# A change to a kernel

A Trainium2 kernel in raw Bass. Each change is traced through the code before it is run; then its result is given, and at the end why.

## The inputs

From the reference program:

~~~python
kernel_name = 'mk_macaron_d1_jaxref_r8_c119d0'
~~~

The reference program's inputs, by name, type and shape:

~~~text
L0_attn_hidden_states: float32 [4, 512, 256]
L0_attn_wq_a: float32 [256, 64]
L0_attn_q_a_norm_w: float32 [64]
L0_attn_wq_b: float32 [64, 2048]
L0_attn_wkv_a: float32 [256, 128]
L0_attn_kv_a_norm_w: float32 [64]
L0_attn_wkv_b: float32 [64, 2048]
L0_attn_wo: float32 [1024, 256]
L0_ffn_gate_kernel: float32 [256, 8]
L0_ffn_w0_kernel: float32 [8, 256, 512]
L0_ffn_w1_kernel: float32 [8, 256, 512]
L0_ffn_wo_kernel: float32 [8, 512, 256]
~~~

## The kernel

This version passes the check below. Parts that the changes do not touch are left out, as marked.

~~~python
import math
from contextlib import ExitStack, contextmanager
import numpy as np
import concourse.bass as bass
from concourse import mybir
F32 = mybir.dt.float32
F32R = mybir.dt.float32r
I32 = mybir.dt.int32
U32 = mybir.dt.uint32
ALU = mybir.AluOpType
ACT = mybir.ActivationFunctionType
AX = mybir.AxisListType
P = 128
B, S, D = 4, 512, 256
T = B * S
NT = T // P
GT = S // P
NG = NT // GT
KC = D // P
E, TOPK, MLP = 8, 2, 512
MC = MLP // P
REGION = T + P
TILES = (T * TOPK + E * (P - 1)) // P
SPARE = TILES - T * TOPK // P
ROW = D + 2
SKIP = 1 << 20
WEXP = 2 * KC * MLP + MC * D
WPIECE = WEXP // 3
NH, HD, ROPE = 16, 64, 64
HALF = ROPE // 2
PAIRS = NH // 2
SCALE = (HD + ROPE) ** -0.5
NPAIR = B * PAIRS
LN_EPS, RMS_EPS = 1e-5, 1e-6
# ... lines 35 to 41 left out
    low, high = max(math.floor(corr(fast)), 0), min(math.ceil(corr(slow)), ROPE - 1)
    if low == high:
        high = high + 0.001
# ... lines 45 to 49 left out
C_ID, C_UP, C_ONE = 0, P, 2 * P
C_IOTA = 3 * P
C_BASE = C_IOTA + E
C_J = C_BASE + E
C_STEP = C_J + TILES
C_HALF = C_STEP + NT
C_KCOS = C_HALF + NT
C_KSIN = C_KCOS + GT * HALF
C_COS = C_KSIN + GT * HALF
C_SIN = C_COS + S
C_ALL = C_SIN + S
def constants():
# ... lines 62 to 73 left out
    c[:, C_COS:C_SIN] = np.tile(cos.T, (4, 1))
    c[:, C_SIN:C_ALL] = np.tile(sin.T, (4, 1))
# ... lines 76 to 78 left out
    def __init__(self, eng, sem):
        self.eng, self.sem, self.done, self.it = eng, sem, 0, 0
        self.per = 0
    @contextmanager
    def loop(self, i, times, per):
        start = self.done
        self.it, self.per = i, per
        yield
        assert self.done - start == per, (self.done - start, per)
        self.it, self.per, self.done = 0, 0, start + times * per
    def step(self, ins):
        ins.then_inc(self.sem, 1)
        self.done += 1
    def settle(self):
        self.eng.wait_ge(self.sem, self.it * self.per + self.done)
def build(nc, x_in, wq_a, qn_w, wq_b, wkv_a, kvn_w, wkv_b, wo, gate, w0, w1, wout, const, ids_in, out):
    xs = nc.dram_tensor("rows_by_expert", [E * REGION + SPARE * P, ROW], F32, kind="Internal").ap()
    xd = nc.dram_tensor("x_after_moe", [T, D], F32, kind="Internal").ap()
    invd = nc.dram_tensor("inverse_sums", [NPAIR, 2 * S], F32, kind="Internal").ap()
    atd = nc.dram_tensor("attended_transposed", [B * PAIRS * P, S], F32, kind="Internal").ap()
    ctx = ExitStack()
    with ctx:
        def sb(name, shape, dt=F32):
            return ctx.enter_context(nc.sbuf_tensor(name, shape, dt))
        def sem(name):
            return ctx.enter_context(nc.semaphore(name))
        def sems(name, n):
            return [sem(f"{name}{k}") for k in range(n)]
        bank = [ctx.enter_context(nc.psum_tensor(f"bank{k}", [P, 512], F32)) for k in range(8)]
# ... lines 108 to 119 left out
        zrow = sb("empty_rows", [P, ROW])
# ... lines 121 to 134 left out
        def area(at, shape, parts=P):
            n = int(np.prod(shape))
            v = shared[0:parts, at:at + n]
            names = "abcd"[:len(shape)]
            return v.rearrange(f"p ({' '.join(names)}) -> p {' '.join(names)}", **dict(zip(names, shape)))
        def split_area(t, at, shape):
            n = int(np.prod(shape))
            names = "abcd"[:len(shape)]
            return t[:, at:at + n].rearrange(f"p ({' '.join(names)}) -> p {' '.join(names)}", **dict(zip(names, shape)))
# ... lines 144 to 222 left out
        raw, rawl, inv, att = ([area((5 + 2 * n + k) * S, [S]) for k in range(2)] for n in range(4))
        invT = area(13 * S, [P], 8)
        vcur = [split_area(split, par * 2 * GT * 3 * HD, [2, GT, 3 * HD]) for par in range(2)]
        o = 4 * GT * 3 * HD
        qh, ql = ([[split_area(split, o + (4 * k + 2 * par + hh) * S, [S]) for hh in range(2)] for par in range(2)]
                  for k in range(2))
# ... lines 229 to 237 left out
               area(o, [KC, S])]
        attl = [area(o + 1024 + k * PAIRS * S, [PAIRS, S]) for k in range(2)]
        const_in, x_in_sem = sem("const_in"), sems("x_group_in", NG)
        attw_in, xd_copied, spare_zeroed = sem("attw_in"), sem("xd_copied"), sem("spare_zeroed")
        zrow_ready = sem("zrow_ready")
        own_v, own_a, own_p = sem("own_v"), sem("own_a"), sem("own_p")
        veps_ready, rstd_ready = sems("veps_ready", 3), sems("rstd_ready", 3)
# ... lines 245 to 251 left out
        carry_ready, counts_psum, tables_ready, tails_zeroed = sems("carry_ready", 2), sems("counts_psum", 2), sems("tables_ready", 2), sems("tails_zeroed", 2)
# ... lines 253 to 268 left out
        wc_high, wc_low_due, wcur_ready = (sem(f"query_weights_{k}") for k in ("high", "low_due", "ready"))
        qa_psum, qb_psum, qz_psum = sem("qa_psum"), sem("qb_psum"), sem("qz_psum")
        ropeA_sb, ropeB_sb, rope_ready = sem("ropeA_sb"), sem("ropeB_sb"), sem("rope_ready")
        qz_high, qz_low, rope_high, rope_low = sem("qz_high"), sem("qz_low"), sem("rope_high"), sem("rope_low")
        v_filled, vcur_ready = sem("v_filled"), sem("values_ready")
        s_psum, max_ready, exp_ready = sem("s_psum"), sem("max_ready"), sem("exp_ready")
        pT_psum, pT_high, pT_low = sem("pT_psum"), sem("pT_high"), sem("pT_low")
        o_psum, raw_sb, raw_added = sem("o_psum"), sem("raw_sb"), sem("raw_added")
        pinv_ready, invT_psum, invT_sb, inv_stored = sem("pinv_ready"), sem("invT_psum"), sem("invT_sb"), sem("inv_stored")
        inv_in = sems("inv_in", 2)
        att_ready, att_stored = sem("att_ready"), sems("att_stored", 2)
        attl_in = sems("attl_in", 2)
        wo_psum, x2_ready, out_stored = sem("wo_psum"), sem("x2_ready"), sems("out_stored", 2)
        block = ctx.enter_context(nc.Block())
        def expert_steps(eng, step):
            step(0, 0)
            for k in (1, 2, 3):
                step(0, k)
            with eng.Fori(1, TILES // 3 - 1) as i:
                for k in (1, 2, 3):
                    step(i, k)
            for k in (1, 2):
                step(TILES // 3 - 1, k)
        def is_first(i, k):
            return isinstance(i, int) and (i, k) == (0, 0)
        def is_last(i, k):
            return isinstance(i, int) and 3 * i + k == TILES - 1
        @block.sync
        def _(sp):
# ... lines 298 to 300 left out
            for g in range(NG):
                sp.dma_start(xall[:, g * GT:(g + 1) * GT, :],
                             x_in[g].rearrange("(t p) d -> p t d", p=P)).then_inc(x_in_sem[g], 16)
            sp.dma_start(wproj[:, :, 0:2 * HD], wkv_a.rearrange("(c p) n -> p c n", p=P)).then_inc(attw_in, 16)
            sp.dma_start(wproj[:, :, 2 * HD:3 * HD], wq_a.rearrange("(c p) n -> p c n", p=P)).then_inc(attw_in, 16)
            sp.dma_start(norm_w[0:HD, 1:2], kvn_w.rearrange("(p a) -> p a", a=1)).then_inc(attw_in, 16)
# ... lines 307 to 309 left out
            sp.dma_start(stage_kv, wkv_b).then_inc(attw_in, 16)
            sp.dma_start(stage_o, wo.rearrange("(h v) n -> v h n", v=HD)).then_inc(attw_in, 16)
            def load_expert(f, e):
                to = wraw[:, bass.ds(e % 2, 1), :].rearrange("p a n -> p (a n)")
                for at, w, chunks, n in ((0, w0, KC, MLP), (KC * MLP, w1, KC, MLP), (2 * KC * MLP, wout, MC, D)):
                    sp.dma_start(to[:, at:at + chunks * n].rearrange("p (c n) -> p c n", c=chunks),
                                 w[bass.ds(e, 1)].rearrange("a (c p) n -> p (a c) n", p=P)).then_inc(w_in[f], 16)
            load_expert(0, 0)
            load_expert(0, 1)
            sp.dma_start(xd, x_in.rearrange("b s d -> (b s) d")).then_inc(xd_copied, 16)
            sp.wait_ge(zrow_ready, 2)
            for k in range(SPARE):
                at = E * REGION + k * P
                sp.dma_start(xs[at:at + P, :], zrow[:, :]).then_inc(spare_zeroed, 16)
            def moe(f):
                sp.wait_ge(tables_ready[f], 1)
                for e in range(E):
                    n = sp.value_load(cnt_i[0:1, e:e + 1], min_val=0, max_val=T)
                    sp.dma_start(xs[bass.ds(n + e * REGION, P), :], zrow[:, :]).then_inc(tails_zeroed[f], 16)
                if f == 0:
                    sp.wait_ge(spare_zeroed, 16 * SPARE)
                sp.wait_ge(tails_zeroed[f], 16 * E)
                for u in range(2):
                    sp.wait_ge(scattered[f][u], 16 * GT * TOPK * NG // 2)
                sp.wait_ge(wlo_ready[f], 3)
                sp.wait_ge(w_in[f], 2 * 48)
                load_expert(f, 2)
                def load_rows(t, v, again):
                    at = sp.value_load(row_tab[0:1, bass.ds(t, 1)], min_val=0, max_val=E * REGION + (SPARE - 1) * P)
                    if again:
                        sp.wait_ge(tag_sb[f], t - 2)
                    sp.dma_start(xslot[v], xs[bass.ds(at, P), :]).then_inc(slots_in[f][v], 16)
                load_rows(0, 0, False)
                load_rows(1, 1, False)
                def step(i, k):
                    t = i * 3 + k
                    if not isinstance(i, int) or t < TILES - 2:
                        load_rows(t + 2, (k + 2) % 3, not isinstance(i, int) or t > 0)
                    if is_first(i, k):
                        return
                    e = sp.value_load(load_tab[0:1, bass.ds(t, 1)], min_val=0, max_val=E - 2)
                    with sp.If(e > 0):
                        sp.wait_ge(wlo_ready[f], e * 3)
                        sp.wait_ge(w_in[f], e * 48 + 48)
                        load_expert(f, e + 1)
                expert_steps(sp, step)
                for v in range(3):
                    sp.wait_ge(added[f][v], 16 * TILES // 3)
# ... lines 358 to 363 left out
            def store(p, par, ready):
                at = sp.snap(p * P) if not isinstance(p, int) else p * P
                sp.wait_ge(att_ready, ready)
                sp.dma_start(atd[bass.ds(at, P), :], att[par]).then_inc(att_stored[par], 16)
# ... lines 368 to 402 left out
        def _(pool):
# ... lines 404 to 406 left out
            def root(n, at, count):
                nc.gpsimd.tensor_tensor(rstd[:, bass.ds(at, count)], veps[:, bass.ds(at, count)],
                                        minus_half[:, 0:count], ALU.pow).then_inc(rstd_ready[n], 1)
# ... lines 410 to 451 left out
            def load_weights(p, used):
                a = p % PAIRS if isinstance(p, int) else pool.snap(p % PAIRS)
                src = wpair[:, bass.ds(a, 1), :, :].rearrange("p a s n -> p (a s) n")
                if used is not None:
                    pool.wait_ge(qz_psum, used)
                nc.gpsimd.tensor_copy(wch, src).then_inc(wc_high, 1)
                pool.wait_ge(wc_high, p + 1)
                pool.sem_inc(wc_low_due, 1)
                nc.gpsimd.tensor_tensor(wcl, src, wch.bitcast(F32), ALU.subtract).then_inc(wcur_ready, 1)
            def load_values(p, par, used):
                if used is not None:
                    pool.wait_ge(o_psum, used)
                high, low = (src[:, bass.ds(p // PAIRS, 1), :, :] for src in (vh, vl))
                for k in range(2):
                    nc.gpsimd.tensor_copy(vcur[par][:, k, :, HD:2 * HD], high.rearrange("p a t n -> p (a t) n"))
                for at in (0, 2 * HD):
                    last = nc.gpsimd.tensor_copy(vcur[par][:, 0, :, at:at + HD], low.rearrange("p a t n -> p (a t) n"))
                last.then_inc(vcur_ready, 1)
            def rope_sum(p, last_used):
                if last_used:
                    pool.wait_ge(rope_low, p * 2)
                pool.wait_ge(ropeB_sb, p + 1)
                nc.gpsimd.tensor_tensor(rope, ropeA, ropeB, ALU.add).then_inc(rope_ready, 1)
            def rope_lower(p, par):
                pool.wait_ge(rope_high, p + 1)
                for hh in range(2):
                    rows_ = slice(hh * HD, (hh + 1) * HD)
                    if hh == 1:
                        pool.wait_ge(rope_low, p * 2 + 1)
                    nc.gpsimd.tensor_tensor(ql[par][hh][rows_], rope[rows_], qh[par][hh][rows_].bitcast(F32),
                                            ALU.subtract).then_inc(rope_low, 1)
                pool.wait_ge(rope_low, p * 2 + 2)
            def add_lower(p, par):
                pool.wait_ge(raw_sb, p * 2 + 2)
                nc.gpsimd.tensor_tensor(raw[par], raw[par], rawl[par], ALU.add).then_inc(raw_added, 1)
            def multiply(p, par, fills, stored):
                if stored is not None:
                    pool.wait_ge(att_stored[par], stored)
                pool.wait_ge(inv_in[par], fills * 32)
                pool.wait_ge(raw_added, p + 1)
                nc.gpsimd.tensor_tensor(att[par], raw[par], inv[par], ALU.mult).then_inc(att_ready, 1)
            pool.wait_ge(folded_w, 2)
            pool.wait_ge(wa_ready, 1)
# ... lines 495 to 503 left out
            load_weights(1, 1)
            rope_sum(0, False)
            rope_lower(0, 0)
            def pair(p, par, fills, stored, last=False):
                if not last:
                    rope_sum(p + 1, True)
                if fills is not None:
                    multiply(p - 2, par, fills, stored)
                if not last:
                    rope_lower(p + 1, 1 - par)
                    load_weights(p + 2, p + 2)
                    load_values(p + 1, 1 - par, None if p_is(p, 0) else p * 4)
                if not p_is(p, 0):
                    add_lower(p - 1, 1 - par)
            def p_is(p, n):
                return isinstance(p, int) and p == n
            pair(0, 0, None, None)
            pair(1, 1, None, None)
            pair(2, 0, 1, None)
            pair(3, 1, 1, None)
            pair(4, 0, 2, 16)
            with pool.Fori(0, NPAIR // 2 - 3) as i:
                for v in range(2):
                    pair(i * 2 + 5 + v, 1 - v, i + 2 + v, (i + 1 + v) * 16)
            pair(NPAIR - 1, 1, NPAIR // 2 - 1, (NPAIR // 2 - 2) * 16, last=True)
            multiply(NPAIR - 2, 0, NPAIR // 2, (NPAIR // 2 - 1) * 16)
            add_lower(NPAIR - 1, 1)
            multiply(NPAIR - 1, 1, NPAIR // 2, (NPAIR // 2 - 1) * 16)
# ... lines 532 to 543 left out
        def _(act):
# ... lines 545 to 552 left out
            def route(f, i, u):
                g = i * 2 + u
                xn_out(2 * f, g, u, xTr[f], logits_psum[f], True)
                act.wait_ge(diff_ready[f], g + 1)
                nc.scalar.activation(e2, diff, ACT.Exp).then_inc(e2_ready[f], 1)
# ... lines 558 to 578 left out
            def split_high(f, e, piece):
                par = e % 2
                nc.scalar.copy(whi[:, bass.ds(par * WEXP + piece * WPIECE, WPIECE)],
                               wraw[:, bass.ds(par, 1), piece * WPIECE:(piece + 1) * WPIECE]
                               .rearrange("p a n -> p (a n)")).then_inc(whi_ready[f], 1)
            def moe(f):
                def xt_high(t, v):
                    act.wait_ge(xt_psum[f], t + 1)
                    nc.scalar.copy(xTh[:, v, :, :].rearrange("p c n -> p (c n)"), bank[0][:, 0:D]).then_inc(xth_sb[f], 1)
                def it_high(t):
                    act.wait_ge(it_psum[f], t + 1)
                    nc.scalar.copy(interTh[:, :, :].rearrange("p c n -> p (c n)"), bank[6][:, :]).then_inc(ith_sb[f], 1)
                def step(i, k):
                    t = i * 3 + k
                    if is_first(i, k):
                        xt_high(0, 0)
                    else:
                        e = act.value_load(split_tab[0:1, bass.ds(t, 1)], min_val=0, max_val=E - 1)
                        it_high(t - 1)
                        with act.If(e > 0):
                            act.wait_ge(w_in[f], e * 48 + 48)
                            split_high(f, e, 0)
                    act.wait_ge(h0_psum[f], t + 1)
                    nc.scalar.activation(gated, bank[4][:, :], ACT.Silu).then_inc(silu_ready[f], 1)
                    if not is_last(i, k):
                        xt_high(t + 1, (k + 1) % 3)
                    if not is_first(i, k):
                        with act.If(e > 0):
                            split_high(f, e, 1)
                            act.wait_ge(y_psum[f], t)
                            split_high(f, e, 2)
                for e in range(2):
                    act.wait_ge(w_in[f], 48 * 2)
                    for piece in range(3):
                        split_high(f, e, piece)
                act.wait_ge(tables_ready[f], 1)
                expert_steps(act, step)
                it_high(TILES - 1)
# ... lines 617 to 628 left out
            def exp(s, k, par, first):
                act.wait_ge(max_ready, s + 1)
                if not first:
                    act.wait_ge(pT_psum, s - 1)
                nc.scalar.activation(prob[k % 2], bank[k % 4][:, :], ACT.Exp,
                                     bias=negmax[:, k % 8:k % 8 + 1],
                                     accum_out=psum[par][:, k % 8:k % 8 + 1]).then_inc(exp_ready, 1)
            def high_probs(p, k, first):
                act.wait_ge(pT_psum, p * 8 + k + 1)
                if k % 2 == 0 and not (first and k < 4):
                    act.wait_ge(o_psum, p * 4 + k // 2 - 1)
                nc.scalar.copy(pTh[k // 2 % 2][:, :, (k % 2) * P:(k % 2 + 1) * P],
                               bank[4 + k % 2][:, :].rearrange("p (c n) -> p c n", c=GT)).then_inc(pT_high, 1)
            def queries_latent(p, par):
                act.wait_ge(qz_psum, p + 1)
                nc.scalar.copy(qh[par][0][HD:P], bank[7][HD:P, :])
                nc.scalar.copy(qh[par][1][0:HD], bank[7][0:HD, :]).then_inc(qz_high, 1)
            def queries_rope(p, par):
                act.wait_ge(rope_ready, p + 1)
                nc.scalar.copy(qh[par][0][0:HD], rope[0:HD])
                nc.scalar.copy(qh[par][1][HD:P], rope[HD:P]).then_inc(rope_high, 1)
            def take_output(p, par, hh, first):
                rows_, low_rows = slice(hh * HD, (hh + 1) * HD), slice((1 - hh) * HD, (2 - hh) * HD)
                act.wait_ge(o_psum, p * 4 + hh * 2 + 2)
                if hh == 0 and not first:
                    act.wait_ge(att_ready, p - 1)
                nc.scalar.copy(raw[par][rows_], bank[6][rows_, :])
                nc.scalar.copy(rawl[par][rows_], bank[6][low_rows, :]).then_inc(raw_sb, 1)
            def take_inverse(p):
                act.wait_ge(invT_psum, p + 1)
                act.wait_ge(inv_stored, p * 16)
                nc.scalar.copy(invT, bank[7][0:8, 0:P]).then_inc(invT_sb, 1)
            def pair(p, par, first, second, last):
                for k in range(8):
                    s = p * 8 + k
                    if k == 2 and not first:
                        take_output(p - 1, 1 - par, 1, False)
                    if k == 6:
                        take_output(p, par, 0, first or second)
                    if not (last and k == 7):
                        exp(s + 1, k + 1, par if k < 7 else 1 - par, first and k < 1)
                    if k == 5 and not first:
                        take_inverse(p - 1)
                    high_probs(p, k, first)
                    if k == 2 and not last:
                        queries_latent(p + 1, 1 - par)
                    if k == 3 and not last:
                        queries_rope(p + 1, 1 - par)
            queries_latent(0, 0)
            queries_rope(0, 0)
            exp(0, 0, 0, True)
            pair(0, 0, True, False, False)
            pair(1, 1, False, True, False)
            pair(2, 0, False, False, False)
            with act.Fori(0, NPAIR // 2 - 2) as i:
                for v in range(2):
                    pair(i * 2 + 3 + v, 1 - v, False, False, False)
            pair(NPAIR - 1, 1, False, False, True)
            take_output(NPAIR - 1, 1, 1, False)
            take_inverse(NPAIR - 1)
            for i in range(NG // 2):
                for u in range(2):
# ... lines 691 to 694 left out
        def _(dve):
            own = Steps(dve, own_v)
            V = nc.vector
# ... lines 698 to 711 left out
            def ln_rows(n, x, at, g, u):
                for j in range(GT):
                    ins = V.tensor_scalar(rows[u][:, j, 0, 0:D], x[:, j, :],
                                          mv[:, bass.ds(at + j, 1), 0:1].rearrange("p a b -> p (a b)"),
                                          rstd[:, bass.ds(at + j, 1)], ALU.subtract, ALU.mult)
                ins.then_inc(xn_ready[n], 1)
# ... lines 718 to 817 left out
            def moe(f):
                def xt_low(t, v):
                    dve.wait_ge(xth_sb[f], t + 1)
                    V.tensor_tensor(xTl[:, v, :, :].rearrange("p c n -> p (c n)"), bank[0][:, 0:D],
                                    xTh[:, v, :, :].rearrange("p c n -> p (c n)").bitcast(F32), ALU.subtract).then_inc(xt_sb[f], 1)
                def it_low(t):
                    dve.wait_ge(ith_sb[f], t + 1)
                    V.tensor_tensor(interTl[:, :, :].rearrange("p c n -> p (c n)"), bank[6][:, :],
                                    interTh[:, :, :].rearrange("p c n -> p (c n)").bitcast(F32), ALU.subtract).then_inc(it_sb[f], 1)
                def multiply(t):
                    dve.wait_ge(h1_psum[f], t + 1)
                    dve.wait_ge(silu_ready[f], t + 1)
                    V.tensor_tensor(inter, gated, bank[5][:, :], ALU.mult).then_inc(inter_ready[f], 1)
                def keep_tag(t, i, k):
                    dve.wait_ge(added[f][k % 3], (i + k // 3) * 16)
                    V.tensor_copy(tag[k % 3].bitcast(I32), xslot[k % 3][:, D:ROW].bitcast(I32)).then_inc(tag_sb[f], 1)
                def scale(t, v):
                    dve.wait_ge(y_psum[f], t + 1)
                    dve.wait_ge(tag_sb[f], t + 1)
                    V.tensor_scalar(ysb[v], bank[7][:, 0:D], tag[v][:, 0:1], None, ALU.mult).then_inc(y_sb[f], 1)
                def step(i, k):
                    t = i * 3 + k
                    if is_first(i, k):
                        xt_low(0, 0)
                    else:
                        e = dve.value_load(split_tab[0:1, bass.ds(t, 1)], min_val=0, max_val=E - 1)
                        it_low(t - 1)
                    if not is_last(i, k):
                        xt_low(t + 1, (k + 1) % 3)
                    if not is_first(i, k):
                        with dve.If(e > 0):
                            split_low(f, e, 0)
                    multiply(t)
                    keep_tag(t, i, k)
                    if not is_first(i, k):
                        scale(t - 1, (k - 1) % 3)
                        with dve.If(e > 0):
                            split_low(f, e, 1)
                            split_low(f, e, 2)
                for e in range(2):
                    for piece in range(3):
                        split_low(f, e, piece)
                dve.wait_ge(tables_ready[f], 1)
                expert_steps(dve, step)
                it_low(TILES - 1)
                scale(TILES - 1, (TILES - 1) % 3)
# ... lines 864 to 926 left out
            def row_max(s, k):
                dve.wait_ge(s_psum, s + 1)
                V.tensor_reduce(negmax[:, k % 8:k % 8 + 1], bank[k % 4][:, :], AX.X, ALU.max, negate=True).then_inc(max_ready, 1)
            def ropes(p, which, first):
                if which == 0:
                    dve.wait_ge(qa_psum, p + 1)
                    if not first:
                        dve.wait_ge(rope_ready, p)
                    V.tensor_tensor(ropeA, bank[7][:, :], qcos, ALU.mult).then_inc(ropeA_sb, 1)
                else:
                    dve.wait_ge(qb_psum, p + 1)
                    V.tensor_tensor(ropeB, bank[7][:, :], qsin, ALU.mult).then_inc(ropeB_sb, 1)
            def latent_lower(p, par):
                dve.wait_ge(qz_high, p + 1)
                for hh, rows_ in ((0, slice(HD, P)), (1, slice(0, HD))):
                    last = V.tensor_tensor(ql[par][hh][rows_], bank[7][rows_, :], qh[par][hh][rows_].bitcast(F32), ALU.subtract)
                last.then_inc(qz_low, 1)
            def low_probs(p, k):
                dve.wait_ge(pT_high, p * 8 + k + 1)
                at = slice((k % 2) * P, (k % 2 + 1) * P)
                V.tensor_tensor(pTl[k // 2 % 2][:, :, at], bank[4 + k % 2][:, :].rearrange("p (c n) -> p c n", c=GT),
                                pTh[k // 2 % 2][:, :, at].bitcast(F32), ALU.subtract).then_inc(pT_low, 1)
            def invert_sums(p, par):
                dve.wait_ge(exp_ready, p * 8 + 8)
                V.reciprocal(pinv[par], psum[par]).then_inc(pinv_ready, 1)
            def pair(p, par, first, second, last):
                for k in range(8):
                    if not (last and k >= 6):
                        row_max(p * 8 + k + 2, k + 2)
                    low_probs(p, k)
                    if k == 3 and not first:
                        invert_sums(p - 1, 1 - par)
                    if k in (0, 1) and not last:
                        ropes(p + 1, k, False)
                    if k == 2 and not last:
                        latent_lower(p + 1, 1 - par)
            ropes(0, 0, True)
            ropes(0, 1, True)
            latent_lower(0, 0)
            row_max(0, 0)
            row_max(1, 1)
            pair(0, 0, True, False, False)
            pair(1, 1, False, True, False)
            pair(2, 0, False, False, False)
            with dve.Fori(0, NPAIR // 2 - 2) as i:
                for v in range(2):
                    pair(i * 2 + 3 + v, 1 - v, False, False, False)
            pair(NPAIR - 1, 1, False, False, True)
            invert_sums(NPAIR - 1, 1)
            own.step(V.memset(carry, 0.0))
            own.settle()
            for i in range(NG // 2):
                if True:
# ... lines 980 to 993 left out
        def _(pe):
# ... lines 995 to 1021 left out
            def counts(f):
                pe.wait_ge(carry_ready[f], NG)
                mm(bank[3][:, 0:E], ones, carry, start=True, stop=True).then_inc(counts_psum[f], 1)
            def moe(f):
                def xt(i, k):
                    t, v = i * 3 + k, k % 3
                    pe.wait_ge(slots_in[f][v], (i + k // 3 + 1) * 16)
                    pe.wait_ge(xt_sb[f], t)
                    for c in range(KC):
                        last = tr(bank[0][:, c * P:(c + 1) * P], xslot[v][:, c * P:(c + 1) * P], ident)
                    last.then_inc(xt_psum[f], 1)
                def product(b, xh, xl, at, first, last):
                    n = b.shape[1]
                    mm(b, xh, whi[:, bass.ds(at, n)], start=first, stop=False)
                    mm(b, xh, wlo[:, bass.ds(at, n)], start=False, stop=False)
                    return mm(b, xl, whi[:, bass.ds(at, n)], start=False, stop=last)
                def hidden(t, v, at, part):
                    b, signal = ((bank[4], h0_psum), (bank[5], h1_psum))[part]
                    if part == 0:
                        pe.wait_ge(xt_sb[f], t + 1)
                        pe.wait_ge(silu_ready[f], t)
                    else:
                        pe.wait_ge(inter_ready[f], t)
                    for c in range(KC):
                        last = product(b[:, :], xTh[:, v, c, :], xTl[:, v, c, :], at + (part * KC + c) * MLP,
                                       c == 0, c == KC - 1)
                    last.then_inc(signal[f], 1)
                def inner_transpose(t):
                    pe.wait_ge(inter_ready[f], t + 1)
                    pe.wait_ge(it_sb[f], t)
                    for c in range(MC):
                        last = tr(bank[6][:, c * P:(c + 1) * P], inter[:, c * P:(c + 1) * P], ident)
                    last.then_inc(it_psum[f], 1)
                def outer(t, at):
                    pe.wait_ge(it_sb[f], t + 1)
                    pe.wait_ge(y_sb[f], t)
                    for c in range(MC):
                        last = product(bank[7][:, 0:D], interTh[:, c, :], interTl[:, c, :],
                                       at + 2 * KC * MLP + c * D, c == 0, c == MC - 1)
                    last.then_inc(y_psum[f], 1)
                def expert_of(t):
                    return pe.value_load(exp_tab[0:1, bass.ds(t, 1)], min_val=0, max_val=E - 1)
                def step(i, k):
                    t = i * 3 + k
                    e = expert_of(t)
                    at = pe.snap((e % 2) * WEXP)
                    if not is_first(i, k):
                        before = pe.snap((expert_of(t - 1) % 2) * WEXP)
                        inner_transpose(t - 1)
                    pe.wait_ge(wlo_ready[f], e * 3 + 3)
                    hidden(t, k % 3, at, 0)
                    if not is_last(i, k):
                        xt(i, k + 1)
                    hidden(t, k % 3, at, 1)
                    if not is_first(i, k):
                        outer(t - 1, before)
                pe.wait_ge(tables_ready[f], 1)
                xt(0, 0)
                expert_steps(pe, step)
                inner_transpose(TILES - 1)
                outer(TILES - 1, pe.snap((expert_of(TILES - 1) % 2) * WEXP))
# ... lines 1083 to 1129 left out
                    last.then_inc(kT_psum, 1)
            def flat(v):
                return v.rearrange("p a n -> p (a n)")
            def queries(p, part, first=False, inverted=None):
                src = flat(cq[:, bass.ds(p // PAIRS, 1), :])
                if part == 0:
                    pe.wait_ge(wcur_ready, p + 1)
                    if not first:
                        pe.wait_ge(qz_low, p)
                    if inverted is not None:
                        pe.wait_ge(invT_sb, inverted)
                else:
                    pe.wait_ge((ropeA_sb, ropeB_sb)[part - 1], p + 1)
                mm(bank[7][:, :], wch[:, part, :], src, start=True, stop=False)
                mm(bank[7][:, :], wcl[:, part, :], src, start=False, stop=True)\
                    .then_inc((qa_psum, qb_psum, qz_psum)[part], 1)
            def scores(p, par, k):
                hh, qt = k // 4, k % 4
                if k == 0:
                    pe.wait_ge(rope_low, p * 2 + 2)
                    pe.wait_ge(qz_low, p + 1)
                high, low = (flat(t[:, bass.ds(p // PAIRS, 1), :]) for t in ((kEh, kOh)[hh], (kEl, kOl)[hh]))
                q_high, q_low = (t[par][hh][:, qt * P:(qt + 1) * P] for t in (qh, ql))
                mm(bank[k % 4][:, :], q_high, high, start=True, stop=False)
                mm(bank[k % 4][:, :], q_high, low, start=False, stop=False)
                mm(bank[k % 4][:, :], q_low, high, start=False, stop=True).then_inc(s_psum, 1)
            def transposed(p, k, first):
                s = p * 8 + k
                pe.wait_ge(exp_ready, s + 1)
                if not (first and k < 2):
                    pe.wait_ge(pT_low, s - 1)
                for c in range(GT):
                    last = tr(bank[4 + k % 2][:, c * P:(c + 1) * P], prob[k % 2][:, c * P:(c + 1) * P], ident)
                last.then_inc(pT_psum, 1)
            def attend(p, par, half, piece, first=False):
                hh, at = half // 2, slice((half % 2) * 2 * P, (half % 2 + 1) * 2 * P)
                if piece == 0:
                    if half == 0:
                        pe.wait_ge(vcur_ready, p + 1)
                    pe.wait_ge(pT_low, p * 8 + half * 2 + 2)
                    if half % 2 == 0 and not (first and half == 0):
                        pe.wait_ge(raw_sb, p * 2 + hh)
                cols = slice((1 - hh) * HD, (1 - hh) * HD + P)
                for c in (2 * piece, 2 * piece + 1):
                    mm(bank[6][:, at], vcur[par][:, 0, c, cols], pTh[half % 2][:, c, :], start=(c == 0), stop=False)
                    last = mm(bank[6][:, at], vcur[par][:, 1, c, cols], pTl[half % 2][:, c, :], start=False, stop=(c == GT - 1))
                if piece == 1:
                    last.then_inc(o_psum, 1)
            def inverse_transpose(p, par):
                pe.wait_ge(pinv_ready, p + 1)
                tr(bank[7][0:8, 0:P], pinv[par], ident).then_inc(invT_psum, 1)
            def pair(p, par, first, last):
                for k in range(8):
                    transposed(p, k, first)
                    if k < 6:
                        scores(p, par, k + 2)
                    elif not last:
                        scores(p + 1, 1 - par, k - 6)
                    if k > 1:
                        attend(p, par, k // 2 - 1, k % 2, first)
                    elif not first:
                        attend(p - 1, 1 - par, 3, k)
                    if k < 3 and not last:
                        queries(p + 1, k, inverted=None if k or (isinstance(p, int) and p < 2) else p - 1)
                    if k == 4 and not first:
                        if not last:
                            pe.wait_ge(qz_low, p + 2)
                        inverse_transpose(p - 1, 1 - par)
            pe.wait_ge(k_low, B)
            pe.wait_ge(v_filled, 1)
            for part in range(3):
                queries(0, part, True)
            scores(0, 0, 0)
            scores(0, 0, 1)
            pair(0, 0, True, False)
            pair(1, 1, False, False)
            pair(2, 0, False, False)
            with pe.Fori(0, NPAIR // 2 - 2) as i:
                for v in range(2):
                    pair(i * 2 + 3 + v, 1 - v, False, False)
            pair(NPAIR - 1, 1, False, True)
            pe.wait_ge(invT_sb, NPAIR - 1)
            inverse_transpose(NPAIR - 1, 1)
            for piece in range(2):
# ... lines 1214 to 1228 left out
_INS = ["L0_attn_hidden_states", "L0_attn_wq_a", "L0_attn_q_a_norm_w", "L0_attn_wq_b", "L0_attn_wkv_a",
        "L0_attn_kv_a_norm_w", "L0_attn_wkv_b", "L0_attn_wo", "L0_ffn_gate_kernel", "L0_ffn_w0_kernel",
        "L0_ffn_w1_kernel", "L0_ffn_wo_kernel"]
def kernel(**inputs):
# ... lines 1233 to 1238 left out
    args = [nc.dram_tensor(n, a.shape, mybir.dt.from_np(a.dtype), kind="ExternalInput").ap() for n, a in arrays.items()]
    out = nc.dram_tensor("out", (B, S, D), F32, kind="ExternalOutput").ap()
# ... lines 1241 to 1244 left out
~~~

## The check

Each version is built for the chip and then run in the instruction-level simulator with its race detector on. The run must end, and the outputs must be finite and agree with the reference within bounds. A version can fail by a data race, a semaphore race, a deadlock, NaN or inf, wrong values, a read of memory that it has not written, or a refusal by the build. The simulator fills memory that was never written with NaN and refuses most reads of bytes that still belong to an earlier tile. The race detector takes semaphore waits and drains, with what follows from them, as order. Queue order serves between TensorE's matmuls and transposes, except in the row-tile case below; on another engine it does not order a compute instruction's write after an earlier compute instruction's read, whatever the distance. It also counts as data races, when nothing orders them, two engines on one PSUM bank and 32-partition quadrant, reads included; two matmuls from different row tiles of one tiling mode into one bank and quadrant; and two Pool instructions in which different Q7 cores both read or both write the same 16 partitions, the cores being counted from each operand's start partition. A wait on an engine's compute instruction covers its earlier compute instructions. Most reads of SBUF or PSUM bytes last written under another tensor's name are refused, padding included.

## Change 1, to the kernel above

~~~diff
--- before.py
+++ after.py
@@ -238,7 +238,7 @@
                area(o, [KC, S])]
         attl = [area(o + 1024 + k * PAIRS * S, [PAIRS, S]) for k in range(2)]
         const_in, x_in_sem = sem("const_in"), sems("x_group_in", NG)
-        attw_in, xd_copied, spare_zeroed = sem("attw_in"), sem("xd_copied"), sem("spare_zeroed")
+        attw_in, xd_copied = sem("attw_in"), sem("xd_copied")
         zrow_ready = sem("zrow_ready")
         own_v, own_a, own_p = sem("own_v"), sem("own_a"), sem("own_p")
         veps_ready, rstd_ready = sems("veps_ready", 3), sems("rstd_ready", 3)
@@ -273,7 +273,7 @@
         v_filled, vcur_ready = sem("v_filled"), sem("values_ready")
         s_psum, max_ready, exp_ready = sem("s_psum"), sem("max_ready"), sem("exp_ready")
         pT_psum, pT_high, pT_low = sem("pT_psum"), sem("pT_high"), sem("pT_low")
-        o_psum, raw_sb, raw_added = sem("o_psum"), sem("raw_sb"), sem("raw_added")
+        o_psum, raw_sb, rawl_sb, raw_added = sem("o_psum"), sem("raw_sb"), sem("raw_low_sb"), sem("raw_added")
         pinv_ready, invT_psum, invT_sb, inv_stored = sem("pinv_ready"), sem("invT_psum"), sem("invT_sb"), sem("inv_stored")
         inv_in = sems("inv_in", 2)
         att_ready, att_stored = sem("att_ready"), sems("att_stored", 2)
@@ -289,6 +289,16 @@
                     step(i, k)
             for k in (1, 2):
                 step(TILES // 3 - 1, k)
+        def head_pairs(eng, pair):
+            for p in range(4):
+                pair(p, p % 2)
+            with eng.Fori(0, (NPAIR - 6) // 2) as i:
+                for v in range(2):
+                    pair(i * 2 + 4 + v, v)
+            for p in (NPAIR - 2, NPAIR - 1):
+                pair(p, p % 2)
+        def among(p, *these):
+            return isinstance(p, int) and p in these
         def is_first(i, k):
             return isinstance(i, int) and (i, k) == (0, 0)
         def is_last(i, k):
@@ -320,15 +330,13 @@
             sp.wait_ge(zrow_ready, 2)
             for k in range(SPARE):
                 at = E * REGION + k * P
-                sp.dma_start(xs[at:at + P, :], zrow[:, :]).then_inc(spare_zeroed, 16)
+                sp.dma_start(xs[at:at + P, :], zrow[:, :]).then_inc(tails_zeroed[0], 16)
             def moe(f):
                 sp.wait_ge(tables_ready[f], 1)
                 for e in range(E):
                     n = sp.value_load(cnt_i[0:1, e:e + 1], min_val=0, max_val=T)
                     sp.dma_start(xs[bass.ds(n + e * REGION, P), :], zrow[:, :]).then_inc(tails_zeroed[f], 16)
-                if f == 0:
-                    sp.wait_ge(spare_zeroed, 16 * SPARE)
-                sp.wait_ge(tails_zeroed[f], 16 * E)
+                sp.wait_ge(tails_zeroed[f], 16 * (E if f else E + SPARE))
                 for u in range(2):
                     sp.wait_ge(scattered[f][u], 16 * GT * TOPK * NG // 2)
                 sp.wait_ge(wlo_ready[f], 3)
@@ -462,11 +470,9 @@
                 if used is not None:
                     pool.wait_ge(o_psum, used)
                 high, low = (src[:, bass.ds(p // PAIRS, 1), :, :] for src in (vh, vl))
-                for k in range(2):
-                    nc.gpsimd.tensor_copy(vcur[par][:, k, :, HD:2 * HD], high.rearrange("p a t n -> p (a t) n"))
-                for at in (0, 2 * HD):
-                    last = nc.gpsimd.tensor_copy(vcur[par][:, 0, :, at:at + HD], low.rearrange("p a t n -> p (a t) n"))
-                last.then_inc(vcur_ready, 1)
+                nc.gpsimd.tensor_copy(vcur[par][:, :, :, HD:2 * HD], high.to_broadcast([P, 2, GT, HD]))
+                nc.gpsimd.tensor_copy(vcur[par][:, 0, :, :].rearrange("p t (n c) -> p t n c", n=3)[:, :, 0:3:2, :],
+                                      low.rearrange("p a t n -> p t a n").to_broadcast([P, GT, 2, HD])).then_inc(vcur_ready, 1)
             def rope_sum(p, last_used):
                 if last_used:
                     pool.wait_ge(rope_low, p * 2)
@@ -483,6 +489,7 @@
                 pool.wait_ge(rope_low, p * 2 + 2)
             def add_lower(p, par):
                 pool.wait_ge(raw_sb, p * 2 + 2)
+                pool.wait_ge(rawl_sb, p * 2 + 2)
                 nc.gpsimd.tensor_tensor(raw[par], raw[par], rawl[par], ALU.add).then_inc(raw_added, 1)
             def multiply(p, par, fills, stored):
                 if stored is not None:
@@ -504,28 +511,27 @@
             load_weights(1, 1)
             rope_sum(0, False)
             rope_lower(0, 0)
-            def pair(p, par, fills, stored, last=False):
+            def pair(p, par, half):
+                last = among(p, NPAIR - 1)
                 if not last:
                     rope_sum(p + 1, True)
-                if fills is not None:
-                    multiply(p - 2, par, fills, stored)
+                if not among(p, NPAIR - 2, NPAIR - 1):
+                    load_weights(p + 2, p + 2)
                 if not last:
                     rope_lower(p + 1, 1 - par)
-                    load_weights(p + 2, p + 2)
-                    load_values(p + 1, 1 - par, None if p_is(p, 0) else p * 4)
-                if not p_is(p, 0):
+                if not among(p, 0):
                     add_lower(p - 1, 1 - par)
-            def p_is(p, n):
-                return isinstance(p, int) and p == n
-            pair(0, 0, None, None)
-            pair(1, 1, None, None)
-            pair(2, 0, 1, None)
-            pair(3, 1, 1, None)
-            pair(4, 0, 2, 16)
-            with pool.Fori(0, NPAIR // 2 - 3) as i:
+                if not among(p, 0, 1):
+                    multiply(p - 2, par, half, None if among(p, 2, 3) else (half - 1) * 16)
+                if not last:
+                    load_values(p + 1, 1 - par, None if among(p, 0) else p * 4)
+            for p in range(4):
+                pair(p, p % 2, p // 2)
+            with pool.Fori(0, (NPAIR - 6) // 2) as i:
                 for v in range(2):
-                    pair(i * 2 + 5 + v, 1 - v, i + 2 + v, (i + 1 + v) * 16)
-            pair(NPAIR - 1, 1, NPAIR // 2 - 1, (NPAIR // 2 - 2) * 16, last=True)
+                    pair(i * 2 + 4 + v, v, i + 2)
+            for p in (NPAIR - 2, NPAIR - 1):
+                pair(p, p % 2, p // 2)
             multiply(NPAIR - 2, 0, NPAIR // 2, (NPAIR // 2 - 1) * 16)
             add_lower(NPAIR - 1, 1)
             multiply(NPAIR - 1, 1, NPAIR // 2, (NPAIR // 2 - 1) * 16)
@@ -641,50 +647,44 @@
                                bank[4 + k % 2][:, :].rearrange("p (c n) -> p c n", c=GT)).then_inc(pT_high, 1)
             def queries_latent(p, par):
                 act.wait_ge(qz_psum, p + 1)
-                nc.scalar.copy(qh[par][0][HD:P], bank[7][HD:P, :])
-                nc.scalar.copy(qh[par][1][0:HD], bank[7][0:HD, :]).then_inc(qz_high, 1)
+                for hh, rows_ in ((0, slice(HD, P)), (1, slice(0, HD))):
+                    nc.scalar.copy(qh[par][hh][rows_], bank[7][rows_, :]).then_inc(qz_high, 1)
             def queries_rope(p, par):
                 act.wait_ge(rope_ready, p + 1)
                 nc.scalar.copy(qh[par][0][0:HD], rope[0:HD])
                 nc.scalar.copy(qh[par][1][HD:P], rope[HD:P]).then_inc(rope_high, 1)
-            def take_output(p, par, hh, first):
-                rows_, low_rows = slice(hh * HD, (hh + 1) * HD), slice((1 - hh) * HD, (2 - hh) * HD)
+            def take_output(p, par, hh):
+                rows_ = slice(hh * HD, (hh + 1) * HD)
                 act.wait_ge(o_psum, p * 4 + hh * 2 + 2)
-                if hh == 0 and not first:
+                if hh == 0 and not among(p, 0, 1):
                     act.wait_ge(att_ready, p - 1)
-                nc.scalar.copy(raw[par][rows_], bank[6][rows_, :])
-                nc.scalar.copy(rawl[par][rows_], bank[6][low_rows, :]).then_inc(raw_sb, 1)
+                nc.scalar.copy(raw[par][rows_], bank[6][rows_, :]).then_inc(raw_sb, 1)
             def take_inverse(p):
                 act.wait_ge(invT_psum, p + 1)
                 act.wait_ge(inv_stored, p * 16)
                 nc.scalar.copy(invT, bank[7][0:8, 0:P]).then_inc(invT_sb, 1)
-            def pair(p, par, first, second, last):
+            def pair(p, par):
+                first, last = among(p, 0), among(p, NPAIR - 1)
                 for k in range(8):
                     s = p * 8 + k
                     if k == 2 and not first:
-                        take_output(p - 1, 1 - par, 1, False)
+                        take_output(p - 1, 1 - par, 1)
                     if k == 6:
-                        take_output(p, par, 0, first or second)
+                        take_output(p, par, 0)
                     if not (last and k == 7):
                         exp(s + 1, k + 1, par if k < 7 else 1 - par, first and k < 1)
+                    high_probs(p, k, first)
+                    if k == (3 if first else 1) and not last:
+                        queries_latent(p + 1, 1 - par)
+                    if k == (4 if first else 3) and not last:
+                        queries_rope(p + 1, 1 - par)
                     if k == 5 and not first:
                         take_inverse(p - 1)
-                    high_probs(p, k, first)
-                    if k == 2 and not last:
-                        queries_latent(p + 1, 1 - par)
-                    if k == 3 and not last:
-                        queries_rope(p + 1, 1 - par)
             queries_latent(0, 0)
             queries_rope(0, 0)
             exp(0, 0, 0, True)
-            pair(0, 0, True, False, False)
-            pair(1, 1, False, True, False)
-            pair(2, 0, False, False, False)
-            with act.Fori(0, NPAIR // 2 - 2) as i:
-                for v in range(2):
-                    pair(i * 2 + 3 + v, 1 - v, False, False, False)
-            pair(NPAIR - 1, 1, False, False, True)
-            take_output(NPAIR - 1, 1, 1, False)
+            head_pairs(act, pair)
+            take_output(NPAIR - 1, 1, 1)
             take_inverse(NPAIR - 1)
             for i in range(NG // 2):
                 for u in range(2):
@@ -936,11 +936,17 @@
                 else:
                     dve.wait_ge(qb_psum, p + 1)
                     V.tensor_tensor(ropeB, bank[7][:, :], qsin, ALU.mult).then_inc(ropeB_sb, 1)
-            def latent_lower(p, par):
-                dve.wait_ge(qz_high, p + 1)
-                for hh, rows_ in ((0, slice(HD, P)), (1, slice(0, HD))):
-                    last = V.tensor_tensor(ql[par][hh][rows_], bank[7][rows_, :], qh[par][hh][rows_].bitcast(F32), ALU.subtract)
-                last.then_inc(qz_low, 1)
+            def latent_lower(p, par, hh):
+                rows_ = (slice(HD, P), slice(0, HD))[hh]
+                dve.wait_ge(qz_high, p * 2 + 1 + hh)
+                V.tensor_tensor(ql[par][hh][rows_], bank[7][rows_, :], qh[par][hh][rows_].bitcast(F32),
+                                ALU.subtract).then_inc(qz_low, 1)
+            def take_output(p, par, hh):
+                rows_, low_rows = slice(hh * HD, (hh + 1) * HD), slice((1 - hh) * HD, (2 - hh) * HD)
+                dve.wait_ge(o_psum, p * 4 + hh * 2 + 2)
+                if hh == 0 and not among(p, 0, 1):
+                    dve.wait_ge(att_ready, p - 1)
+                V.tensor_copy(rawl[par][rows_], bank[6][low_rows, :]).then_inc(rawl_sb, 1)
             def low_probs(p, k):
                 dve.wait_ge(pT_high, p * 8 + k + 1)
                 at = slice((k % 2) * P, (k % 2 + 1) * P)
@@ -949,29 +955,33 @@
             def invert_sums(p, par):
                 dve.wait_ge(exp_ready, p * 8 + 8)
                 V.reciprocal(pinv[par], psum[par]).then_inc(pinv_ready, 1)
-            def pair(p, par, first, second, last):
+            def pair(p, par):
+                first, last = among(p, 0), among(p, NPAIR - 1)
                 for k in range(8):
+                    if k == 2 and not first:
+                        take_output(p - 1, 1 - par, 1)
+                    if k == 6:
+                        take_output(p, par, 0)
                     if not (last and k >= 6):
                         row_max(p * 8 + k + 2, k + 2)
                     low_probs(p, k)
-                    if k == 3 and not first:
+                    if first and k == 0:
+                        ropes(1, 0, False)
+                    if k == (1 if first else 0) and not last:
+                        ropes(p + 1, 1, False)
+                    if k in ((3, 4) if first else (2, 3)) and not last:
+                        latent_lower(p + 1, 1 - par, k - (3 if first else 2))
+                    if k == 4 and not first:
                         invert_sums(p - 1, 1 - par)
-                    if k in (0, 1) and not last:
-                        ropes(p + 1, k, False)
-                    if k == 2 and not last:
-                        latent_lower(p + 1, 1 - par)
+                    if k == 7 and not among(p, NPAIR - 2, NPAIR - 1):
+                        ropes(p + 2, 0, False)
             ropes(0, 0, True)
             ropes(0, 1, True)
-            latent_lower(0, 0)
+            latent_lower(0, 0, 0)
+            latent_lower(0, 0, 1)
             row_max(0, 0)
             row_max(1, 1)
-            pair(0, 0, True, False, False)
-            pair(1, 1, False, True, False)
-            pair(2, 0, False, False, False)
-            with dve.Fori(0, NPAIR // 2 - 2) as i:
-                for v in range(2):
-                    pair(i * 2 + 3 + v, 1 - v, False, False, False)
-            pair(NPAIR - 1, 1, False, False, True)
+            head_pairs(dve, pair)
             invert_sums(NPAIR - 1, 1)
             own.step(V.memset(carry, 0.0))
             own.settle()
@@ -1130,14 +1140,14 @@
                     last.then_inc(kT_psum, 1)
             def flat(v):
                 return v.rearrange("p a n -> p (a n)")
-            def queries(p, part, first=False, inverted=None):
+            def queries(p, part):
                 src = flat(cq[:, bass.ds(p // PAIRS, 1), :])
                 if part == 0:
                     pe.wait_ge(wcur_ready, p + 1)
-                    if not first:
-                        pe.wait_ge(qz_low, p)
-                    if inverted is not None:
-                        pe.wait_ge(invT_sb, inverted)
+                    if not among(p, 0):
+                        pe.wait_ge(qz_low, p * 2)
+                    if not among(p, 0, 1, 2):
+                        pe.wait_ge(invT_sb, p - 2)
                 else:
                     pe.wait_ge((ropeA_sb, ropeB_sb)[part - 1], p + 1)
                 mm(bank[7][:, :], wch[:, part, :], src, start=True, stop=False)
@@ -1147,7 +1157,7 @@
                 hh, qt = k // 4, k % 4
                 if k == 0:
                     pe.wait_ge(rope_low, p * 2 + 2)
-                    pe.wait_ge(qz_low, p + 1)
+                    pe.wait_ge(qz_low, p * 2 + 2)
                 high, low = (flat(t[:, bass.ds(p // PAIRS, 1), :]) for t in ((kEh, kOh)[hh], (kEl, kOl)[hh]))
                 q_high, q_low = (t[par][hh][:, qt * P:(qt + 1) * P] for t in (qh, ql))
                 mm(bank[k % 4][:, :], q_high, high, start=True, stop=False)
@@ -1169,6 +1179,7 @@
                     pe.wait_ge(pT_low, p * 8 + half * 2 + 2)
                     if half % 2 == 0 and not (first and half == 0):
                         pe.wait_ge(raw_sb, p * 2 + hh)
+                        pe.wait_ge(rawl_sb, p * 2 + hh)
                 cols = slice((1 - hh) * HD, (1 - hh) * HD + P)
                 for c in (2 * piece, 2 * piece + 1):
                     mm(bank[6][:, at], vcur[par][:, 0, c, cols], pTh[half % 2][:, c, :], start=(c == 0), stop=False)
@@ -1178,7 +1189,8 @@
             def inverse_transpose(p, par):
                 pe.wait_ge(pinv_ready, p + 1)
                 tr(bank[7][0:8, 0:P], pinv[par], ident).then_inc(invT_psum, 1)
-            def pair(p, par, first, last):
+            def pair(p, par):
+                first, last = among(p, 0), among(p, NPAIR - 1)
                 for k in range(8):
                     transposed(p, k, first)
                     if k < 6:
@@ -1189,25 +1201,23 @@
                         attend(p, par, k // 2 - 1, k % 2, first)
                     elif not first:
                         attend(p - 1, 1 - par, 3, k)
-                    if k < 3 and not last:
-                        queries(p + 1, k, inverted=None if k or (isinstance(p, int) and p < 2) else p - 1)
+                    if first and k < 2:
+                        queries(1, k)
+                    if k == (2 if first else 0) and not last:
+                        queries(p + 1, 2)
                     if k == 4 and not first:
                         if not last:
-                            pe.wait_ge(qz_low, p + 2)
+                            pe.wait_ge(qz_low, p * 2 + 4)
                         inverse_transpose(p - 1, 1 - par)
+                    if k >= 6 and not among(p, NPAIR - 2, NPAIR - 1):
+                        queries(p + 2, k - 6)
             pe.wait_ge(k_low, B)
             pe.wait_ge(v_filled, 1)
             for part in range(3):
-                queries(0, part, True)
+                queries(0, part)
             scores(0, 0, 0)
             scores(0, 0, 1)
-            pair(0, 0, True, False)
-            pair(1, 1, False, False)
-            pair(2, 0, False, False)
-            with pe.Fori(0, NPAIR // 2 - 2) as i:
-                for v in range(2):
-                    pair(i * 2 + 3 + v, 1 - v, False, False)
-            pair(NPAIR - 1, 1, False, True)
+            head_pairs(pe, pair)
             pe.wait_ge(invT_sb, NPAIR - 1)
             inverse_transpose(NPAIR - 1, 1)
             for piece in range(2):
~~~

### Trace

1. The hunks, in order.
- Semaphores: `spare_zeroed` is dropped, `rawl_sb` added.
- `head_pairs` (p = 0..3, a loop, then 30 and 31) and `among` are added.
- SP: spare-row DMAs now increment `tails_zeroed[0]`, with one wait for `16 * (E if f else E + SPARE)`.
- Pool `load_values`: four copies into `vcur` become two broadcast copies.
- Pool `add_lower` also waits on `rawl_sb`; `pair` is reordered and takes `half`.
- ACT: `queries_latent` increments `qz_high` twice; `take_output` keeps only `raw`; `take_inverse`, `queries_latent` and `queries_rope` move; the loop becomes `head_pairs`.
- DVE: `latent_lower` is split by `hh`; a new `take_output` fills `rawl` from bank 6; `ropes` and `invert_sums` move; the loop becomes `head_pairs`.
- PE: `qz_low` counts double; `attend` waits on `rawl_sb`; `queries(p + 2, 0/1)` move to k = 6, 7 and part 2 to k = 0; the loop becomes `head_pairs`.

2. Zeroing. TILES = (4096 + 1016) // 128 = 39 and SPARE = 39 - 32 = 7. For f = 0 there are 7 + 8 DMAs of 16, so 240, and the wait is 16 * 15 = 240. For f = 1 it is 128. Could a partial count satisfy the wait? It asks for the whole total, so every DMA must have finished. The scatter lines are left out; the only printed wait on this semaphore is this one.

3. `load_values`. `vcur[par]` is [2, 4, 192]. The first copy writes [P, 2, 4, 64] at columns 64..127 from `high`, broadcast over dim 1. The second writes plane 0, thirds 0 and 2, from `low` as [P, 4, 2, 64]. These are the same bytes as before, all SBUF, all from partition 0, so each Q7 core keeps to its own partitions. Reuse: `load_values(p + 1)` waits `o_psum` at 4p, reached by `attend(p - 1, ..., 3, 1)`, the last reader of that parity.

4. Loop ranges. NPAIR = 32; `(NPAIR - 6) // 2` = 13 trips give p = 4..29. Pool's `half` is i + 2 = p // 2. For p = 4 `multiply(2)` waits `inv_in` 64 bytes' worth of nothing: the figure is a semaphore count, 2 * 32 = 64, and `att_stored` 16. For p = 31 they are 15 * 32 and 14 * 16, the old last values. `load_weights(p + 2)` is skipped at p = 30 and 31, so the last weights are those of pair 31, and PE's largest wait is `wcur_ready` 32.

5. Bank 7 in a middle pair, p = 10. PE k = 0 runs `queries(11, 2)` after `ropeB_sb` 12 (DVE k = 0). ACT k = 1 copies rows 64..127, then rows 0..63, raising `qz_high` to 23, then 24. DVE k = 2 reads rows 64..127 after 23 while ACT may still be reading rows 0..63. Is that a bank conflict? The halves are different quadrants, and the Trainium skill's PSUM page states that different quadrants of one bank do not collide. DVE's second half waits for 24.
PE k = 4 waits `qz_low` 24 before the inverse transpose. At k = 6 `queries(12, 0)` waits `qz_low` 24 and `invT_sb` 10, which is `take_inverse(9)` at ACT k = 5. `queries(12, 1)` waits `ropeA_sb` 13, from DVE k = 7. Every reader is closed by a wait.

6. The first pair, p = 0. PE runs queries(1, 0..2) at k = 0, 1, 2; DVE does `ropes(1, 0)` at k = 0 and `ropes(1, 1)` at k = 1; ACT takes the latents at k = 3 and DVE lowers them at 3 and 4. `queries(1, 0)` needs `qz_low` 2, supplied by the two prologue `latent_lower` calls. `queries(2, 0)` at k = 6 needs 4, reached at DVE k = 4. No inverse has been transposed yet, matching `among(p, 0, 1, 2)`.

7. Cycle through the moved work? For p = 10: Pool `rope_sum(11)` needs DVE k = 0, `load_weights(12)` needs `qz_psum` 12 from PE k = 0, `rope_lower(11)` needs ACT k = 3, `add_lower(9)` needs `raw_sb` and `rawl_sb` 20 from k = 2, then `multiply(8)` raises `att_ready` to 9. ACT and DVE wait for 9 only at k = 6. PE k = 4 waits for `pinv_ready` 10; DVE k = 4 first needs `s_psum` 87, issued by PE before its wait. No cycle appears here. The SP attention loop is left out.

8. Reuse of `psum`, `rope` and `qh`. ACT first rewrites `psum[1 - par]` in `exp` at k = 7, after `max_ready` from DVE k = 6, later than `invert_sums` at k = 4. `ropeA` is rewritten after `rope_ready` p + 2. `qh[1 - par]` is rewritten after `qz_psum` p + 2, which PE completes after the previous pair's scores.

9. Bank 6 and `rawl`. ACT reads `rows_`, DVE reads `low_rows`, the opposite 64 partitions, for one `hh`. Could ACT at hh = 0 meet DVE at hh = 1, both on rows 0..63? DVE hh = 1 waits `o_psum` 4p + 4, and PE's half 2 waited `raw_sb` 2p + 1, so ACT is finished. `rawl[par]` is rewritten after `att_ready` p - 1, which follows `add_lower(p - 2)`. The middle trips are ordered.

10. Count `rawl_sb` to the end. Its only increment is `V.tensor_copy(rawl[par][rows_], bank[6][low_rows, :]).then_inc(rawl_sb, 1)` in DVE's `take_output`. Each DVE pair calls `take_output(p, par, 0)` at k = 6 and, unless first, `take_output(p - 1, 1 - par, 1)` at k = 2. Pair 0 gives 1; pairs 1..31 give 2 each: 1 + 62 = 63. The hh = 1 half of pair 31 must come after the loop.
ACT has it: `take_output(NPAIR - 1, 1, 1)` follows `head_pairs(act, pair)`, so `raw_sb` reaches 64. In DVE, `head_pairs(dve, pair)` is followed directly by `invert_sums(NPAIR - 1, 1)` and `own.step(V.memset(carry, 0.0))`. No call is there.

11. Could unseen lines supply it? `rawl_sb` and DVE's `take_output` are new names, and the left-out lines are unchanged, so none of them increments it. Pool then runs `add_lower(NPAIR - 1, 1)`, whose wait is `pool.wait_ge(rawl_sb, p * 2 + 2)` = 64. The value stops at 63. Pool never issues the last add, `raw_added` stays at 31, and the last `multiply` and its store cannot happen.

12. Does anything fail sooner? PE's greatest `rawl_sb` wait in pair 31 is 63 (hh = 1), which is met, and steps 2 to 9 closed. Step 4's wording on `inv_in` is corrected thus: it is simply the count 64. The forecast is a hang on every schedule: Pool waits for `rawl_sb` 64 with no remaining producer, after the 32 pairs have otherwise run.

Verdict before the run: it deadlocks (chance of passing: 3 in 100).

### Result

The version deadlocked.

~~~text
DeadlockException: Deadlock detected!
simulate(): machine quiescent with 7 timeline(s) still parked — deadlock:
  The program has branches, so an instruction said to be still to come may never run.
  Core 0: PL is stuck at I-2131 (TensorTensor, kernel.py:493): raw_low_sb (Sem239) is 63 and must be >= 64. Everything found on this core that adds to it has run; DVE I-5756 (TensorCopy, kernel.py:949) is the last in program order.
  Core 0: DVE is stuck at I-5766 (EventSemaphore, just before kernel.py:996): x_group_in0 (Sem101) is 48 and must be >= 64. SP I-901 (DMACopy, kernel.py:401) would add 16, but comes 9 instructions after I-889, where SP is stuck; 1 more instruction would add to it.
  Core 0: ACT is stuck at I-3503 (TensorCopy, kernel.py:555): xn_ready2 (Sem119) is 0 and must be >= 1. DVE I-5792 (TensorScalarPtr, kernel.py:714) would add 1, but comes 18 instructions after I-5766, where DVE is stuck; 3 more instructions would add to it.
  Core 0: SP is stuck at I-889 (DMACopy, kernel.py:375): att_ready (Sem247) is 31 and must be >= 32. PL I-2135 (TensorTensor, kernel.py:499) would add 1, but comes 2 instructions after I-2131, where PL is stuck.
  Core 0: PE is stuck at I-9588 (EventSemaphore, just before kernel.py:1233): attl_in0 (Sem250) is 0 and must be >= 16. SP I-903 (DMACopy, kernel.py:404) would add 16, but comes 10 instructions after I-889, where SP is stuck; 1 more instruction would add to it.
~~~

## Trying a fix

Step 10 found this: Pool's parked wait, `raw_low_sb` 63 against 64, is `add_lower(NPAIR - 1, 1)`, short of DVE's copy for pair 31, hh = 1. The repair supplies it after `invert_sums(NPAIR - 1, 1)`, because PE's final inverse transpose waits on that.

~~~diff
--- before.py
+++ after.py
@@ -984,4 +984,5 @@
             head_pairs(dve, pair)
             invert_sums(NPAIR - 1, 1)
+            take_output(NPAIR - 1, 1, 1)
             own.step(V.memset(carry, 0.0))
             own.settle()
~~~

The added copy waits for `o_psum` 128 and raises `rawl_sb` to 64, so the last add, multiply and store can run. Placed before `invert_sums` it would likely close a cycle, as PE's tail needs `pinv_ready` 32 first. ACT and DVE read opposite halves of bank 6, which are different quadrants. The store, and the loads SP issues behind it, follow the copy through `raw_added` and `att_ready`. The remaining risk is a fault in the final phase that the hang hid. Chance of passing: 92 in 100.

The patched version passed the check.

The pass confirms that the one missing copy caused the hang and that no other fault shows under this check; the patched version was not run on a chip. It cures the fault: the copy both raises the count and fills the missing rows of `rawl[1]`. It undoes no line of the change and adds no other wait. The cycle forecast for the opposite placement rests partly on PE's left-out tail and was not run.

## Why change 1 failed

The deciding rule comes from the code: a wait must not exceed the sum of all increments that can reach its semaphore.

In the passing kernel ACT copied both halves in one `take_output`, signalled by `raw_sb` alone, and called it after the loop, so one tail call served both halves.

A chip would hang too (not run): the Trainium skill's page "Debugging Trainium Hangs" names unsatisfiable semaphore waits as a usual cause.

The trace in hindsight. Step 10 decided it: the count of 63, and the tail call that ACT has and DVE lacks. Step 11 carried it to Pool's wait; its predicted `raw_added` of 31 agrees with the reported `att_ready` of 31, since the multiply for pair 30 precedes the stuck add.

Step 7 left the SP attention loop open because its lines are left out, and step 2 the scatter lines. The runs settle both as regards deadlock: SP got through the first MoE and as far as I-889, and the patched version, with the single added call, passes. Step 4's phrase "64 bytes' worth of nothing" was false; step 12 put it right as the count 64.

To carry over. When a change adds a semaphore or alters its count, sum the increments over prologue, loop and tail, and compare the sum with the largest wait. Where one engine's copy, staggered across loop trips, is split between two engines, check also that each tail call has its twin on the second engine.
